# A change to a kernel

A Trainium2 kernel in raw Bass. Each change is traced through the code before it is run; then its result is given, and at the end why.

## The inputs

From the reference program:

~~~python
kernel_name = 'mk_vit_tower_postln_d1_tok_img768_r4_e30c38'
~~~

The reference program's inputs, by name, type and shape:

~~~text
x: float32 [16, 3, 96, 96]
L0_tok_W_emb: float32 [768, 192]
L0_tok_b_emb: float32 [192]
L0_tok_pos_embedding: float32 [1, 37, 192]
L0_tok_cls_token: float32 [1, 1, 192]
L0_attn_Wq: float32 [12, 192, 16]
L0_attn_Wk: float32 [12, 192, 16]
L0_attn_Wv: float32 [12, 192, 16]
L0_attn_bq: float32 [12, 16]
L0_attn_bk: float32 [12, 16]
L0_attn_bv: float32 [12, 16]
L0_attn_Wo: float32 [192, 192]
L0_attn_bo: float32 [192]
L0_ffn_Wr: float32 [192, 8]
L0_ffn_br: float32 [8]
L0_ffn_Wgu: float32 [8, 192, 384]
L0_ffn_bgu: float32 [8, 384]
L0_ffn_Wd: float32 [8, 192, 192]
L0_ffn_bd: float32 [8, 192]
~~~

## The kernel

This version passes the check below. Parts that the changes do not touch are left out, as marked.

~~~python
from contextlib import ExitStack
import concourse.bass as bass
from concourse import mybir
F32 = mybir.dt.float32
F32R = mybir.dt.float32r
BF16 = mybir.dt.bfloat16
U32 = mybir.dt.uint32
ALU = mybir.AluOpType
ACT = mybir.ActivationFunctionType
AX_X = mybir.AxisListType.X
P = 128
IMAGES, SEQ, D = 16, 37, 192
TOKENS = IMAGES * SEQ
HALF = TOKENS // 2
DB = D - P
PATCH_DIM = 768
CHUNKS = PATCH_DIM // P
HEADS, HD = 12, 16
PAIRS, MEMBERS = IMAGES // 2, 2
QG = 3
QH = HEADS // QG
VG = 4
VH = HEADS // VG
VW = 64
PAIR_TOKENS = MEMBERS * SEQ
SCORES = HEADS * SEQ
KEYS = VH * SEQ
EXPERTS, INNER = 8, 192
FT = EXPERTS * INNER // P
TILES = 5
PADDED = TILES * P
LAST = TOKENS - (TILES - 1) * P
PARTS = [(0, 2), (2, 5)]
X_RING = 4
LOTS = 6
TL = FT // LOTS
LOT_GU = TL * P
LOT = 4 * LOT_GU + TL * D
PIECES = 2 * LOTS
PIECE = LOT // 2
STAGES = 4
ATT_SCALE = 0.25
ALPHA, LIMIT, EPS = 1.702, 7.0, 1e-5
MASKED = -1e37
_COLS = [("pos_a", SEQ), ("pos_b", SEQ), ("bemb_a", 1), ("bemb_b", 1), ("cls_a", 1), ("cls_b", 1),
         ("bq", QG), ("bk", QG), ("bv", 2), ("bg", FT), ("bu", FT), ("br", EXPERTS),
         ("wr_a", EXPERTS), ("wr_b", EXPERTS), ("head_mask", QH), ("value_mask", VH * HD),
         ("causal", SEQ), ("ident", P), ("bd", D)]
COL = {}
_at = 0
for _name, _n in _COLS:
    COL[_name] = (_at, _at + _n)
    _at += _n
SMALL = _at
def part_range(part):
    a, b = PARTS[part]
    return a * P, min(b * P, TOKENS) - a * P
def build_program(nc, x_t, w_emb, small, w_qk, w_v, w_o, sel, w_experts, out):
    with ExitStack() as ctx:
        def sb(stack, name, shape, dt=F32):
            return stack.enter_context(nc.sbuf_tensor(name, shape, dt))
        def sem(name):
            return ctx.enter_context(nc.semaphore(name))
        sm = sb(ctx, "sm", [P, SMALL])
        ident_bf = sb(ctx, "ident_bf", [P, P], BF16)
        causal_bf = sb(ctx, "causal_bf", [P, SEQ], BF16)
        bu1 = sb(ctx, "bu1", [P, FT])
        eps = sb(ctx, "eps", [P, 1])
        expert_ids = sb(ctx, "expert_ids", [P, EXPERTS])
        wr_sb = sb(ctx, "wr_sb", [P, 2, 2, EXPERTS], F32R)
        bd_hi = sb(ctx, "bd_hi", [P, D], F32R)
        bd_lo = sb(ctx, "bd_lo", [P, D], F32R)
# ... lines 73 to 97 left out
        with ExitStack() as early:
# ... lines 99 to 104 left out
            wqk_raw = sb(early, "wqk_raw", [P, 2, 2, D])
            wv_raw = sb(early, "wv_raw", [P, 2, D])
        experts_hi = sb(ctx, "experts_hi", [P, LOTS, LOT], F32R)
        experts_lo = sb(ctx, "experts_lo", [P, LOTS, LOT], F32R)
        ctx_t = sb(ctx, "ctx_t", [P, 2, PADDED])
        with ExitStack() as att:
            keys = sb(att, "keys", [P, QG, PAIRS, QH, SEQ])
            values = sb(att, "values", [KEYS, MEMBERS, PAIRS, VG, VW])
            queries = sb(att, "queries", [P, QG, PAIRS, PAIR_TOKENS])
            rep = [sb(att, f"rep_{n}", [P, IMAGES, VH, SEQ], F32R) for n in ("ahi", "alo", "bst")]
            wv_hi = sb(att, "wv_hi", [P, 2, D], F32R)
            wv_lo = sb(att, "wv_lo", [P, 2, D], F32R)
            with ExitStack() as proj:
                wqk_hi = sb(proj, "wqk_hi", [P, 2, 2, QG, 3 * DB], F32R)
                wqk_lo = sb(proj, "wqk_lo", [P, 2, 2, QG, 3 * DB], F32R)
                h_ahi = sb(proj, "h_ahi", [P, TOKENS], F32R)
                h_alo = sb(proj, "h_alo", [P, TOKENS], F32R)
                h_bst = sb(proj, "h_bst", [P, TOKENS], F32R)
                all_keys = sb(proj, "all_keys", [P, 2, PAIRS, SEQ])
            shifted = sb(att, "shifted", [PAIR_TOKENS, 2, SCORES])
            expd = sb(att, "expd", [PAIR_TOKENS, 2, SCORES])
            probs = sb(att, "probs", [PAIR_TOKENS, 2, SCORES])
            probs_t = sb(att, "probs_t", [KEYS, 2, VG, PAIR_TOKENS])
            top_score = sb(att, "top_score", [PAIR_TOKENS, 2, HEADS])
            prob_sum = sb(att, "prob_sum", [PAIR_TOKENS, 2, HEADS])
            prob_inv = sb(att, "prob_inv", [PAIR_TOKENS, 2, HEADS])
            NMAX = part_range(1)[1]
            GU_RING, RING = 5, 5
            gate = sb(att, "gate", [P, GU_RING, NMAX])
            up = sb(att, "up", [P, GU_RING, NMAX])
        sig = sb(ctx, "sig", [P, RING, NMAX])
# ... lines 136 to 143 left out
        bank = [ctx.enter_context(nc.psum_tensor(f"bank{i}", [P, 512], F32)) for i in range(8)]
        x_in = [sem(f"x_in{c}") for c in range(CHUNKS)]
        we_first_in, we_in, small_in, wqk_in, wv_in, wo_in, sel_in = (
            sem(n) for n in ("we_first_in", "we_in", "small_in", "wqk_in", "wv_in", "wo_in", "sel_in"))
        stage_in = [sem(f"stage_in{i}") for i in range(PIECES)]
        out_done = [sem(f"out_done{i}") for i in range(3)]
        shift2_done, last_done = sem("shift2_done"), sem("last_done")
        warm_done = sem("warm_done")
        zeros_done = sem("zeros_done")
        zero_fill = sem("zero_fill")
        pool_zero = sem("pool_zero")
        prep_done = sem("prep_done")
        x_hi_done, x_lo_done = sem("x_hi_done"), sem("x_lo_done")
        we_hi_done, we_lo_done = sem("we_hi_done"), sem("we_lo_done")
        emb_chunk, emb_done = sem("emb_chunk"), sem("emb_done")
        res_b_part, res_done, h_hi_done, h_lo_done = sem("res_b_part"), sem("res_done"), sem("h_hi_done"), sem("h_lo_done")
        wqk_hi_done, wqk_lo_done = sem("wqk_hi_done"), sem("wqk_lo_done")
        qk_ps, q_done, k_done, all_keys_done = (sem(n) for n in ("qk_ps", "q_done", "k_done", "all_keys_done"))
        rep_done, v_ps, v_done = sem("rep_done"), sem("v_ps"), sem("v_done")
        scores_ps, top_done, shift_done, exp_done = (
            sem(n) for n in ("scores_ps", "top_done", "shift_done", "exp_done"))
        sum_done, inv_done, probs_done = sem("sum_done"), sem("inv_done"), sem("probs_done")
        probs_ps, probs_t_done, ctx_ps, ctx_done = (
            sem(n) for n in ("probs_ps", "probs_t_done", "ctx_ps", "ctx_done"))
        y_ps, stats_done, mv_done, std_done, rstd_done, h1_done = (
            sem(n) for n in ("y_ps", "stats_done", "mv_done", "std_done", "rstd_done", "h1_done"))
        h1t_ps, h1_hi_done, h1_lo_done = sem("h1t_ps"), sem("h1_hi_done"), sem("h1_lo_done")
        logit_ps, router, share_done, route_done = (
            sem(n) for n in ("logit_ps", "router", "share_done", "route_done"))
        route_ps, route_hi_done, route_lo_done = (
            sem(n) for n in ("route_ps", "route_hi_done", "route_lo_done"))
        split_hi, split_done = sem("split_hi"), sem("split_done")
        wv_hi_done, wv_lo_done, sel_done = sem("wv_hi_done"), sem("wv_lo_done"), sem("sel_done")
        spread_ps, gate_ps, up_ps = sem("spread_ps"), sem("gate_ps"), sem("up_ps")
        spread_done, gate_done, up_done, sig_done = (
            sem(n) for n in ("spread_done", "gate_done", "up_done", "sig_done"))
        sigw_done, glu_done, hid_done = sem("sigw_done"), sem("glu_done"), sem("hid_done")
        hid_hi_done, hid_lo_done, down_ps = sem("hid_hi_done"), sem("hid_lo_done"), sem("down_ps")
        y2_done, stats2_done, mv2_done, std2_done, rstd2_done, result_done = (
            sem(n) for n in ("y2_done", "stats2_done", "mv2_done", "std2_done", "rstd2_done", "result_done"))
        def col(name, rows=P):
            a, b = COL[name]
            return sm[0:rows, a:b]
        units = [(part, t) for part in range(2) for t in range(FT)]
        UNITS = len(units)
        SPREAD = (2, 2, (8, 16))
        HIDDEN = (4, 4, (8, 13, 18))
        LO = (5, 5, (9, 14, 19))
        DOWN = (6, 6, (10, 15, 20))
        def due(u, step):
            lag, first, sooner = step
            def upto(v):
                return min(UNITS, v + 1 - lag + sum(v >= c for c in sooner)) if v >= first else 0
            return range(upto(u - 1), upto(u))
        GLU_ON_DVE = 2
        LAST_STEP = UNITS + DOWN[0] - len(DOWN[2])
        FIRST_PART_DOWN = next(u for u in range(LAST_STEP) if FT - 1 in due(u, DOWN))
        def tiles_down(u):
            return sum(PARTS[part][1] - PARTS[part][0] for part, _ in units[:u + 1])
        def acc(i):
            rows = LAST if i == TILES - 1 else P
            j = i if i < 2 else 0
            return bank[DOWN_BANK[i]][0:rows, j * D:(j + 1) * D]
        def expert_weights(t, half):
            at = (t % TL) * P
            return [slice((2 * r + half) * LOT_GU + at, (2 * r + half) * LOT_GU + at + P) for r in range(2)]
        def down_weights(t):
            at = 4 * LOT_GU + (t % TL) * D
            return slice(at, at + D)
        QK_BANK = (5, 6, 7, 4, 0, 1)
        SCORES_BANK, VALUES_BANK, PROBS_BANK, CTX_BANK = (6, 7), (4, 2), 5, 3
        Y_BANK = (0, 1, 7, 5, 3)
        H1T_BANK = ((2, 0), (5, 7))
        ROUTER_BANK = (4, 5)
        GATE_BANK, UP_BANK = (0, 2), (1, 6)
        DOWN_BANK = (4, 4, 5, 7, 4)
        def spread_bank(u):
            return 7 if 3 <= u < FT and u % 2 else 3
        WARM_UP = 9
        POSITIONS = 16
        PREP = 21
        def slots(t, half):
            return t.rearrange("d (m p k) -> d p m k", m=MEMBERS, p=PAIRS)[:, 4 * half:4 * half + 4]
        def qk_bank(g, w):
            return bank[QK_BANK[2 * g + 1 - w]][:, 0:HALF].rearrange("d (p k) -> d p k", p=PAIRS)
        def by_pair(t):
            return t.rearrange("d (p m k) -> d p m k", p=PAIRS // 2, m=MEMBERS)
        block = ctx.enter_context(nc.Block())
        @block.sync
        def _(sp):
            sp.dma_start(we_raw[:, 0, :], w_emb[:, 0, :]).then_inc(we_first_in, 16)
            for c in range(CHUNKS):
                sp.dma_start(x_raw[:, c, :], x_t[:, c, :]).then_inc(x_in[c], 16)
                if c == 0:
                    sp.dma_start(we_raw[:, 1:, :], w_emb[:, 1:, :]).then_inc(we_in, 16)
            sp.dma_start(wqk_raw[:], w_qk).then_inc(wqk_in, 16)
            sp.dma_start(sm[:], small).then_inc(small_in, 16)
            sp.dma_start(wv_raw[:], w_v).then_inc(wv_in, 16)
            sp.dma_start(sel_raw[:], sel).then_inc(sel_in, 16)
            for k in range(PIECES):
# ... lines 244 to 249 left out
            def store(n, a, b):
                sp.dma_start(out[a * P:b * P, :].rearrange("(i t) d -> t i d", t=P), result[:, a:b, :])\
                    .then_inc(out_done[n], 16)
# ... lines 253 to 261 left out
        def _(pool):
            pool.memset(wqk_hi[:].bitcast(F32), 0.0).then_inc(pool_zero, 1)
            for c in range(CHUNKS):
                pool.wait_ge(we_first_in if c == 0 else we_in, 16)
                pool.tensor_scalar(we_sb[:, c, 0:D], we_raw[:, c, :], 1.0, 1.0, ALU.mult, ALU.mult)\
                    .then_inc(we_hi_done, 1)
                pool.wait_ge(we_hi_done, c + 1)
                pool.tensor_tensor(we_sb[:, c, 2 * P:3 * P], we_raw[:, c, 0:P], we_sb[:, c, 0:P].bitcast(F32),
                                   ALU.subtract).then_inc(we_lo_done, 1)
                pool.tensor_tensor(we_sb[:, c, D:2 * P], we_raw[:, c, P:D], we_sb[:, c, P:D].bitcast(F32),
                                   ALU.subtract).then_inc(we_lo_done, 1)
            pool.wait_ge(wqk_in, 16)
            pool.wait_ge(pool_zero, 1)
            pool.wait_ge(zero_fill, 1)
            for r in range(2):
                for w in range(2):
                    dst = wqk_hi[:, w, r, :, DB:2 * DB]
                    src = wqk_raw[:, w, r, :].rearrange("p (g c) -> p g c", g=QG)
                    pool.tensor_scalar(dst, src, 1.0, 1.0, ALU.mult, ALU.mult).then_inc(wqk_hi_done, 1)
                    pool.wait_ge(wqk_hi_done, 2 * r + w + 1)
                    pool.tensor_tensor(wqk_lo[:, w, r, :, DB:2 * DB], src, dst.bitcast(F32),
                                       ALU.subtract).then_inc(wqk_lo_done, 1)
            pool.memset(queries[:], 0.0).then_inc(pool_zero, 1)
            needs = ((2, 0), (2, 2), (4, 4))
            for dst, src, (hi, lo) in zip(rep, (h_ahi, h_alo, h_bst), needs):
# ... lines 287 to 290 left out
                pool.tensor_scalar(dst[:], view.unsqueeze(2).broadcast_to([P, IMAGES, VH, SEQ]), 1.0, 1.0,
                                   ALU.mult, ALU.mult).then_inc(rep_done, 1)
            pool.memset(sel_sb[:].bitcast(F32), 0.0).then_inc(pool_zero, 1)
            pool.wait_ge(sel_in, 16)
            pool.wait_ge(pool_zero, 3)
            pool.tensor_scalar(sel_sb[0:40, :], sel_raw[:], 1.0, 1.0, ALU.mult, ALU.mult).then_inc(sel_done, 1)
            pool.memset(ctx_t[:, :, TOKENS:PADDED], 0.0).then_inc(pool_zero, 1)
            pool.wait_ge(emb_done, 4)
            pool.wait_ge(wqk_lo_done, 4)
            pool.wait_ge(wv_lo_done, 1)
            pool.wait_ge(sel_done, 1)
            def split_lo(k):
                lot, cols = k // 2, slice(k % 2 * PIECE, (k % 2 + 1) * PIECE)
                pool.wait_ge(split_hi, k + 1)
                pool.tensor_tensor(experts_lo[:, lot, cols], stage[:, k % STAGES, :],
                                   experts_hi[:, lot, cols].bitcast(F32), ALU.subtract).then_inc(split_done, 1)
            split_lo(0)
            split_lo(1)
            for p in range(PAIRS):
# ... lines 310 to 313 left out
                pool.tensor_tensor(
                    probs[:, p % 2, :].rearrange("q (h k) -> q h k", h=HEADS),
                    expd[:, p % 2, :].rearrange("q (h k) -> q h k", h=HEADS),
                    prob_inv[:, p % 2, :].unsqueeze(2).broadcast_to([PAIR_TOKENS, HEADS, SEQ]),
                    ALU.mult).then_inc(probs_done, 1)
                if p < PAIRS - 2:
                    split_lo(p + 2)
# ... lines 321 to 339 left out
        def _(act):
            def deviations(*tiles):
                for i in tiles:
                    act.wait_ge(mv_done, i + 1)
                    act.activation(std[:, i:i + 1], mv[:, i, 1:2], ACT.Sqrt, bias=eps[:]).then_inc(std_done, 1)
            def h1_rounded(part):
                c0 = PARTS[part][0] * P
                n = (PARTS[part][1] - PARTS[part][0]) * P
                bank_a, bank_b = H1T_BANK[part]
                act.wait_ge(h1t_ps, 2 * part + 1)
                act.activation(h1_ahi[:, c0:c0 + n], bank[bank_a][:, 0:n], ACT.Copy).then_inc(h1_hi_done, 1)
                act.wait_ge(h1t_ps, 2 * part + 2)
                act.activation(h1_bst[0:DB, c0:c0 + n], bank[bank_b][0:DB, 0:n], ACT.Copy)\
                    .then_inc(h1_hi_done, 1)
            def shares(part):
                a, b = PARTS[part]
                act.wait_ge(router, 6 * part + 5)
                for k, sign in ((0, 1.0), (1, -1.0)):
                    act.activation(share[:, k, a:b], gap[:, a:b], ACT.Sigmoid, scale=sign).then_inc(share_done, 1)
            def route_rounded(part):
                a, b = PARTS[part]
                act.wait_ge(route_ps, part + 1)
                act.activation(route_st[0:EXPERTS, a * P:b * P],
                               bank[ROUTER_BANK[part]][0:EXPERTS, 0:(b - a) * P],
                               ACT.Copy).then_inc(route_hi_done, 1)
            act.wait_ge(prep_done, 1)
            act.activation(warm[:], eps[:], ACT.Exp).then_inc(warm_done, 1)
            for c in range(CHUNKS):
                act.wait_ge(x_in[c], 16)
                if c >= X_RING:
                    act.wait_ge(emb_chunk, c - X_RING + 1)
                act.activation(x_hi[:, c % X_RING, :], x_raw[:, c, :], ACT.Copy).then_inc(x_hi_done, 1)
            act.wait_ge(wv_in, 16)
            act.activation(wv_hi[:], wv_raw[:], ACT.Copy).then_inc(wv_hi_done, 1)
            for n in range(4):
                half, res, dst = n % 2, (res_a[:], res_b[0:DB, :])[n // 2], (h_ahi[:], h_bst[0:DB, :])[n // 2]
                cols = slice(half * HALF, (half + 1) * HALF)
                act.wait_ge(res_done, n + 1)
                act.activation(slots(dst, half), by_pair(res[:, cols]), ACT.Copy).then_inc(h_hi_done, 1)
            def split_hi_piece(k):
                lot, cols = k // 2, slice(k % 2 * PIECE, (k % 2 + 1) * PIECE)
                act.wait_ge(stage_in[k], 16)
                act.activation(experts_hi[:, lot, cols], stage[:, k % STAGES, :], ACT.Copy).then_inc(split_hi, 1)
            act.wait_ge(emb_done, 4)
            split_hi_piece(0)
            split_hi_piece(1)
            act.wait_ge(pool_zero, 2)
            for g in range(QG):
                act.wait_ge(qk_ps, 2 * g + 1)
                if g >= 2:
                    act.wait_ge(k_done, QH * (g - 1))
                act.activation(all_keys[:, g % 2], qk_bank(g, 1), ACT.Identity,
                               bias=sm[:, COL["bk"][0] + g:COL["bk"][0] + g + 1]).then_inc(all_keys_done, 1)
                act.wait_ge(qk_ps, 2 * g + 2)
                src = qk_bank(g, 0)
                for m in range(MEMBERS):
                    rows = slice(m * DB, (m + 1) * DB)
                    act.activation(queries[rows, g, :, m * SEQ:(m + 1) * SEQ], src[rows], ACT.Identity,
                                   bias=sm[rows, COL["bq"][0] + g:COL["bq"][0] + g + 1]).then_inc(q_done, 1)
            for p in range(PAIRS + 3):
                if p < PAIRS:
                    act.wait_ge(shift_done, p + 1)
                    if p >= 2:
                        act.wait_ge(probs_done, p - 1)
                    act.activation(expd[:, p % 2, :], shifted[:, p % 2, :], ACT.Exp, scale=ATT_SCALE)\
                        .then_inc(exp_done, 1)
                if 2 <= p < PAIRS + 2 and p != PAIRS:
# ... lines 407 to 410 left out
                    act.activation(probs_t[:, q % 2].rearrange("k g q -> k (g q)"),
                                   bank[PROBS_BANK][0:KEYS, 0:VG * PAIR_TOKENS], ACT.Copy)\
                        .then_inc(probs_t_done, 1)
                if p >= 3 and p != PAIRS:
                    q = p - 3
                    act.wait_ge(ctx_ps, q + 1)
                    for c in range(2):
                        act.activation(ctx_t[:, c, q * PAIR_TOKENS:(q + 1) * PAIR_TOKENS],
                                       bank[CTX_BANK][:, c * PAIR_TOKENS:(c + 1) * PAIR_TOKENS], ACT.Identity,
                                       bias=sm[:, COL["bv"][0] + c:COL["bv"][0] + c + 1]).then_inc(ctx_done, 1)
                if p < PAIRS - 1:
                    split_hi_piece(p + 2)
# ... lines 423 to 435 left out
            def hidden_hi(u):
                n = part_range(units[u][0])[1]
                r = u % RING
                act.wait_ge(hid_done, u + 1)
                if u >= RING:
                    act.wait_ge(down_ps, tiles_down(u - RING))
                act.activation(hid_hi[:, r, 0:n], hid[:, r, 0:n], ACT.Copy).then_inc(hid_hi_done, 1)
            for u in range(LAST_STEP):
                if u < UNITS:
# ... lines 445 to 462 left out
                for v in due(u, HIDDEN):
                    if v == UNITS - 2:
                        act.wait_ge(mv2_done, 2)
                        act.activation(std[:, 0:2], mv[:, 0:2, 1], ACT.Sqrt, bias=eps[:]).then_inc(std2_done, 1)
                    hidden_hi(v)
                if u == 3:
# ... lines 469 to 471 left out
            act.wait_ge(mv2_done, TILES)
            act.activation(std[:, 2:TILES], mv[:, 2:TILES, 1], ACT.Sqrt, bias=eps[:]).then_inc(std2_done, 1)
            i = TILES - 1
            act.wait_ge(shift2_done, 1)
            act.activation(result[0:LAST, i, :], acc(i), ACT.Identity, bias=shift2[0:LAST, :],
                           scale=rstd[0:LAST, i:i + 1]).then_inc(last_done, 1)
        @block.vector
        def _(dve):
            dve.memset(zeros_bf[:], 0.0).then_inc(zeros_done, 1)
            dve.memset(eps[:], EPS).then_inc(prep_done, 1)
            dve.memset(route_st[:].bitcast(F32), 0.0).then_inc(prep_done, 1)
            dve.memset(res_a[:, TOKENS:PADDED], 0.0).then_inc(prep_done, 1)
            dve.memset(res_b[:], 0.0).then_inc(prep_done, 1)
            for e in range(EXPERTS):
                dve.memset(expert_ids[:, e:e + 1], float(e)).then_inc(prep_done, 1)
            dve.memset(wqk_lo[:].bitcast(F32), 0.0).then_inc(zero_fill, 1)
            for c in range(CHUNKS):
                dve.wait_ge(x_hi_done, c + 1)
                if c >= X_RING:
                    dve.wait_ge(emb_chunk, c - X_RING + 1)
                dve.tensor_tensor(x_lo[:, c % X_RING, :], x_raw[:, c, :], x_hi[:, c % X_RING, :].bitcast(F32),
                                  ALU.subtract).then_inc(x_lo_done, 1)
            dve.wait_ge(small_in, 16)
            for part, rows in (("a", P), ("b", DB)):
                pos, bias, cls = (col(f"{n}_{part}", rows) for n in ("pos", "bemb", "cls"))
                dve.tensor_scalar(pos[:, 1:SEQ], pos[:, 1:SEQ], bias, None, ALU.add).then_inc(prep_done, 1)
                dve.tensor_scalar(pos[:, 0:1], pos[:, 0:1], cls, None, ALU.add).then_inc(prep_done, 1)
            dve.wait_ge(prep_done, POSITIONS)
            def embedded(n):
                half, res, rows, part = n % 2, (res_a[:], res_b[0:DB, :])[n // 2], (P, DB)[n // 2], "ab"[n // 2]
                dve.wait_ge(emb_done, n + 1)
                dve.tensor_tensor(
                    res[:, half * HALF:(half + 1) * HALF].rearrange("d (b k) -> d b k", k=SEQ),
                    bank[n][0:rows, 0:HALF].rearrange("d (b k) -> d b k", k=SEQ),
                    col(f"pos_{part}", rows).unsqueeze(1).broadcast_to([rows, IMAGES // 2, SEQ]),
                    ALU.add).then_inc(res_done if n < 2 else res_b_part, 1)
                if n >= 2:
                    dve.wait_ge(res_b_part, n - 1)
                    dve.tensor_tensor(res[:, half * HALF:(half + 1) * HALF],
                                      res[:, half * HALF:(half + 1) * HALF], bank[n][DB:P, 0:HALF], ALU.add)\
                        .then_inc(res_done, 1)
            def rests(n):
                half, res = n % 2, (res_a[:], res_b[0:DB, :])[n // 2]
                hi, lo = ((h_ahi[:], h_alo[:]), (h_bst[0:DB, :], h_bst[DB:P, :]))[n // 2]
                dve.wait_ge(res_done, n + 1)
                dve.wait_ge(h_hi_done, n + 1)
                dve.tensor_tensor(slots(lo, half), by_pair(res[:, half * HALF:(half + 1) * HALF]),
                                  slots(hi.bitcast(F32), half), ALU.subtract).then_inc(h_lo_done, 1)
            for n in range(5):
                if n < 4:
                    embedded(n)
                if n >= 1:
                    rests(n - 1)
            dve.wait_ge(wv_hi_done, 1)
            dve.tensor_tensor(wv_lo[:], wv_raw[:], wv_hi[:].bitcast(F32), ALU.subtract)\
                .then_inc(wv_lo_done, 1)
            dve.memset(values[:, :, :, :, VH * HD:VW], 0.0).then_inc(zero_fill, 1)
            dve.tensor_copy(ident_bf[:], col("ident")).then_inc(prep_done, 1)
            dve.tensor_copy(causal_bf[:], col("causal")).then_inc(prep_done, 1)
            dve.tensor_scalar(bu1[:], col("bu"), 1.0, None, ALU.add).then_inc(prep_done, 1)
            wr = sm[:, COL["wr_a"][0]:COL["wr_b"][1]].rearrange("d (r e) -> d r e", r=2)
            dve.tensor_copy(wr_sb[:, :, 0], wr).then_inc(prep_done, 1)
            dve.tensor_copy(bd_hi[:], col("bd")).then_inc(prep_done, 1)
            dve.wait_ge(prep_done, PREP)
            dve.tensor_tensor(wr_sb[:, :, 1], wr, wr_sb[:, :, 0].bitcast(F32), ALU.subtract).then_inc(prep_done, 1)
            dve.tensor_tensor(bd_lo[:], col("bd"), bd_hi[:].bitcast(F32), ALU.subtract)\
                .then_inc(prep_done, 1)
            for g in range(QG):
                dve.wait_ge(all_keys_done, g + 1)
                for h in range(QH):
                    keep = sm[:, COL["head_mask"][0] + h:COL["head_mask"][0] + h + 1]
                    dve.tensor_scalar(keys[:, g, :, h, :], all_keys[:, g % 2], keep, None, ALU.mult)\
                        .then_inc(k_done, 1)
            def value_rows(p):
                dve.wait_ge(v_ps, p + 1)
                if p == 0:
                    dve.wait_ge(zero_fill, 2)
                src = bank[VALUES_BANK[p % 2]][0:KEYS, 0:MEMBERS * D].rearrange("k (s c) -> k s c", c=VH * HD)
                keep = col("value_mask", KEYS).unsqueeze(1).broadcast_to([KEYS, MEMBERS * VG, VH * HD])
                dst = values[:, :, p, :, 0:VH * HD]
                dve.tensor_tensor(dst, src.rearrange("k (m g) c -> k m g c", m=MEMBERS),
                                  keep.rearrange("k (m g) c -> k m g c", m=MEMBERS), ALU.mult)\
                    .then_inc(v_done, 1)
            def by_head(t):
                return t.rearrange("q (h k) -> q h k", h=HEADS)
            def pair_step(p):
                if p < PAIRS:
# ... lines 559 to 566 left out
                if p < PAIRS:
# ... lines 568 to 570 left out
                    dve.tensor_tensor(by_head(shifted[:, p % 2, :]), src,
                                      top_score[:, p % 2, :].unsqueeze(2).broadcast_to([PAIR_TOKENS, HEADS, SEQ]),
                                      ALU.subtract).then_inc(shift_done, 1)
                if p >= 1:
                    dve.wait_ge(sum_done, q + 1)
# ... lines 576 to 578 left out
            def norm_stats(i):
                dve.wait_ge(y_ps, i + 1)
                dve.bn_stats(stats[:, i, :], bank[Y_BANK[i]][:, 0:D]).then_inc(stats_done, 1)
                dve.wait_ge(stats_done, i + 1)
                dve.bn_aggr(mv[:, i, :], stats[:, i, :]).then_inc(mv_done, 1)
            def norm_apply(i):
                dve.wait_ge(std_done, i + 1)
                dve.reciprocal(rstd[:, i:i + 1], std[:, i:i + 1]).then_inc(rstd_done, 1)
                dve.wait_ge(rstd_done, i + 1)
                dve.wait_ge(mv_done, i + 1)
                dve.tensor_scalar(h1[:, i, :], bank[Y_BANK[i]][:, 0:D], mv[:, i, 0:1], rstd[:, i:i + 1],
                                  ALU.subtract, ALU.mult).then_inc(h1_done, 1)
            def h1_rests(part):
                c0 = PARTS[part][0] * P
                n = (PARTS[part][1] - PARTS[part][0]) * P
                bank_a, bank_b = H1T_BANK[part]
                dve.wait_ge(h1_hi_done, 2 * part + 1)
                dve.tensor_tensor(h1_alo[:, c0:c0 + n], bank[bank_a][:, 0:n],
                                  h1_ahi[:, c0:c0 + n].bitcast(F32), ALU.subtract).then_inc(h1_lo_done, 1)
                dve.wait_ge(h1_hi_done, 2 * part + 2)
                dve.tensor_tensor(h1_bst[DB:P, c0:c0 + n], bank[bank_b][0:DB, 0:n],
                                  h1_bst[0:DB, c0:c0 + n].bitcast(F32), ALU.subtract).then_inc(h1_lo_done, 1)
            for p in range(PAIRS + 1):
                if p == 0:
# ... lines 603 to 659 left out
            def share_out(part):
# ... lines 661 to 664 left out
                for k in range(2):
                    ins = dve.tensor_tensor(pick[:, k, a:b, :], pick[:, k, a:b, :],
                                            share[:, k, a:b].unsqueeze(2).broadcast_to([P, n, EXPERTS]),
                                            ALU.mult)
                ins.then_inc(route_done, 1)
                dve.wait_ge(route_done, 3 * part + 2)
                dve.tensor_tensor(route[:, a:b, :], pick[:, 0, a:b, :], pick[:, 1, a:b, :], ALU.add)\
                    .then_inc(route_done, 1)
            def route_rests(part):
                a, b = PARTS[part]
                dve.wait_ge(route_hi_done, part + 1)
                dve.tensor_tensor(route_st[32:40, a * P:b * P], bank[ROUTER_BANK[part]][0:EXPERTS, 0:(b - a) * P],
                                  route_st[0:EXPERTS, a * P:b * P].bitcast(F32), ALU.subtract)\
                    .then_inc(route_lo_done, 1)
            def gates(u):
                part, t = units[u]
                n = part_range(part)[1]
                r = u % GU_RING
                dve.wait_ge(gate_ps, u + 1)
                if u >= GU_RING:
                    dve.wait_ge(glu_done, u - GU_RING + 1)
                dve.tensor_scalar(gate[:, r, 0:n], bank[GATE_BANK[u % 2]][:, 0:n],
                                  sm[:, COL["bg"][0] + t:COL["bg"][0] + t + 1], LIMIT, ALU.add, ALU.min)\
                    .then_inc(gate_done, 1)
                dve.wait_ge(up_ps, u + 1)
                if u >= GU_RING:
                    dve.wait_ge(hid_done, u - GU_RING + 1)
                dve.tensor_scalar(up[:, r, 0:n], bank[UP_BANK[u % 2]][:, 0:n], bu1[:, t:t + 1], LIMIT + 1.0,
                                  ALU.add, ALU.min).then_inc(up_done, 1)
            def hidden(u):
                n = part_range(units[u][0])[1]
                r = u % RING
                if u >= UNITS - GLU_ON_DVE:
                    dve.wait_ge(sigw_done, u + 1)
                    dve.wait_ge(hid_done, u - RING + 1)
                    dve.tensor_tensor(glu[:, r, 0:n], sig_w[:, r, 0:n], gate[:, u % GU_RING, 0:n], ALU.mult)\
                        .then_inc(glu_done, 1)
                dve.wait_ge(glu_done, u + 1)
# ... lines 703 to 706 left out
                dve.scalar_tensor_tensor(out=hid[:, r, 0:n], in0=up[:, u % GU_RING, 0:n], scalar=1.0 - LIMIT,
                                         in1=glu[:, r, 0:n], op0=ALU.max, op1=ALU.mult).then_inc(hid_done, 1)
            def hidden_lo(u):
                n = part_range(units[u][0])[1]
                r = u % RING
                dve.wait_ge(hid_hi_done, u + 1)
                if u >= RING:
                    dve.wait_ge(down_ps, tiles_down(u - RING))
                dve.tensor_tensor(hid_lo[:, r, 0:n], hid[:, r, 0:n], hid_hi[:, r, 0:n].bitcast(F32),
                                  ALU.subtract).then_inc(hid_lo_done, 1)
            def sum_h1(i):
                dve.wait_ge(down_ps, tiles_down(FT - 1))
                dve.tensor_tensor(y2[:, i, :], acc(i), h1[:, i, :], ALU.add).then_inc(y2_done, 1)
            def before_norm(i):
                return y2[:, i, :] if i < 2 else acc(i)
            def sum_stats(*tiles):
                for i in tiles:
                    rows = LAST if i == TILES - 1 else P
                    if i < 2:
                        dve.wait_ge(y2_done, i + 1)
                    else:
                        dve.wait_ge(down_ps, tiles_down(UNITS - 1) - (TILES - 1 - i))
                    dve.bn_stats(stats[0:rows, i, :], before_norm(i)).then_inc(stats2_done, 1)
                for n, i in enumerate(tiles):
                    rows = LAST if i == TILES - 1 else P
                    dve.wait_ge(stats2_done, tiles[0] + n + 1)
                    dve.bn_aggr(mv[0:rows, i, :], stats[0:rows, i, :]).then_inc(mv2_done, 1)
            def results(lot, tiles):
# ... lines 735 to 743 left out
                for i in tiles:
                    rows = LAST if i == TILES - 1 else P
                    dve.tensor_scalar(result[0:rows, i, :], before_norm(i), mv[0:rows, i, 0:1],
                                      rstd[0:rows, i:i + 1], ALU.subtract, ALU.mult).then_inc(result_done, 1)
            norm_stats(2)
            h1_rests(0)
# ... lines 750 to 789 left out
        def _(pe):
# ... lines 791 to 794 left out
            HI_TERMS = ((0, a_hi), (1, a_hi), (2, b_both), (3, b_both), (0, a_lo), (1, a_lo))
            LO_TERMS = ((0, a_hi), (1, a_hi), (2, b_both), (3, b_both))
            def embed(b, w, x, c, start, stop):
                half = b % 2
                return pe.matmul(bank[b][:, 0:HALF], we_sb[:, c, w],
                                 x[:, c % X_RING, half * HALF:(half + 1) * HALF], start=start, stop=stop)
# ... lines 801 to 819 left out
            A_HI, A_LO, B_ALL = ((wqk_hi, 0, h_ahi), (wqk_lo, 0, h_ahi)), ((wqk_hi, 0, h_alo),), \
                ((wqk_hi, 1, h_bst), (wqk_lo, 1, h_bst))
            def query_keys(n, terms):
                g, w = n // 2, 1 - n % 2
                for m in range(MEMBERS):
                    wc = slice(DB - m * DB, DB - m * DB + P)
                    hc = slice(m * HALF, (m + 1) * HALF)
                    for wt, r, h in terms:
                        mm = pe.matmul(bank[QK_BANK[n]][:, 0:HALF], wt[:, w, r, g, wc], h[:, hc],
                                       start=(h is h_ahi and m == 0 and wt is wqk_hi),
                                       stop=(h is h_bst and m == 1 and wt is wqk_lo))
                if h is h_bst:
                    mm.then_inc(qk_ps, 1)
            EARLY = 4
            pe.wait_ge(wqk_lo_done, 2)
# ... lines 835 to 839 left out
                query_keys(n, A_LO)
            pe.wait_ge(wqk_lo_done, 4)
            pe.wait_ge(h_hi_done, 4)
            pe.wait_ge(h_lo_done, 4)
            for n in range(2 * QG):
                if n < EARLY:
                    query_keys(n, B_ALL)
                else:
                    query_keys(n, A_HI + A_LO + B_ALL)
            def scores(p):
                ps = bank[SCORES_BANK[p % 2]]
                if p == 0:
                    pe.wait_ge(prep_done, PREP + 2)
                    pe.wait_ge(q_done, 2 * QG)
                    pe.wait_ge(k_done, QG * QH)
                if p >= 2:
                    pe.wait_ge(shift_done, p - 1)
                pe.matmul(ps[0:PAIR_TOKENS, 0:SCORES].rearrange("q (h k) -> q h k", h=HEADS),
                          ident_bf[0:PAIR_TOKENS, 0:PAIR_TOKENS],
                          causal_bf[0:PAIR_TOKENS, :].unsqueeze(1).broadcast_to([PAIR_TOKENS, HEADS, SEQ]),
                          start=True, stop=False)
                for g in range(QG):
                    mm = pe.matmul(ps[0:PAIR_TOKENS, g * QH * SEQ:(g + 1) * QH * SEQ], queries[:, g, p, :],
                                   keys[:, g, p].rearrange("d h k -> d (h k)"), start=False, stop=(g == QG - 1))
                mm.then_inc(scores_ps, 1)
            def pair_values(p):
                if p == 0:
                    pe.wait_ge(rep_done, 3)
                    pe.wait_ge(wv_lo_done, 1)
                    pe.wait_ge(q_done, 2 * QG - 2)
                if p >= 2:
                    pe.wait_ge(v_done, p - 1)
                for m in range(MEMBERS):
                    terms = ((rep[0], wv_hi, 0), (rep[0], wv_lo, 0), (rep[1], wv_hi, 0),
                             (rep[2], wv_hi, 1), (rep[2], wv_lo, 1))
                    for k, (h, wt, r) in enumerate(terms):
# ... lines 876 to 879 left out
            def turn(p):
                pe.wait_ge(probs_done, p + 1)
                if p >= 1:
                    pe.wait_ge(probs_t_done, p)
                for g in range(VG):
                    mm = pe.transpose(bank[PROBS_BANK][0:KEYS, g * PAIR_TOKENS:(g + 1) * PAIR_TOKENS],
                                      probs[:, p % 2, g * KEYS:(g + 1) * KEYS],
                                      sm[0:PAIR_TOKENS, COL["ident"][0]:COL["ident"][0] + PAIR_TOKENS])
                mm.then_inc(probs_ps, 1)
            def contexts(p):
                pe.wait_ge(probs_t_done, p + 1)
                pe.wait_ge(v_done, p + 1)
                if p >= 1:
                    pe.wait_ge(ctx_done, 2 * p)
                for m in range(MEMBERS):
                    for g in range(VG):
                        r0, c0 = VW * (g % 2), (g // 2) * PAIR_TOKENS + m * SEQ
                        mm = pe.matmul(bank[CTX_BANK][r0:r0 + VW, c0:c0 + SEQ], values[:, m, p, g, :],
                                       probs_t[:, p % 2, g, m * SEQ:(m + 1) * SEQ], start=True, stop=True)
                mm.then_inc(ctx_ps, 1)
            ident = col("ident")
            def project(i):
                cols = slice(i * P, (i + 1) * P)
                y = bank[Y_BANK[i]]
                pe.matmul(y[:, 0:D], ctx_t[:, 0, cols], wo_sb[:, 0, :], start=True, stop=False)
                pe.matmul(y[:, 0:D], ctx_t[:, 1, cols], wo_sb[:, 1, :], start=False, stop=False)
                pe.matmul(y[:, 0:P], res_a[:, cols], ident, start=False, stop=False)
                pe.matmul(y[:, P:D], res_b[:, cols], ident[:, 0:DB], start=False, stop=True)\
                    .then_inc(y_ps, 1)
            def turn_h1(part):
                a, b = PARTS[part]
                pe.wait_ge(h1_done, b)
                for r, (c0, c1) in enumerate(((0, P), (P, D))):
                    for i in range(a, b):
                        mm = pe.transpose(bank[H1T_BANK[part][r]][0:c1 - c0, (i - a) * P:(i - a + 1) * P],
                                          h1[:, i, c0:c1], ident)
                    mm.then_inc(h1t_ps, 1)
            def router_logits(part, tiles):
                a, b = PARTS[part]
                pe.wait_ge(h1_hi_done, 2 * part + 2)
                pe.wait_ge(h1_lo_done, 2 * part + 2)
                if part == 0:
                    pe.wait_ge(v_done, PAIRS)
                for i in tiles:
                    cols = slice(i * P, (i + 1) * P)
                    for k, (h, r) in enumerate(((h1_ahi, 0), (h1_alo, 0), (h1_bst, 1))):
                        mm = pe.matmul(bank[ROUTER_BANK[part]][:, (i - a) * 2 * EXPERTS:(i - a + 1) * 2 * EXPERTS],
                                       h[:, cols], wr_sb[:, r].rearrange("d s e -> d (s e)"),
                                       start=(k == 0), stop=(k == 2))
                if tiles[-1] == b - 1:
                    mm.then_inc(logit_ps, 1)
            def gate_up(u):
                part, t = units[u]
                t0, n = part_range(part)
                lot = t // TL
                if t == 0:
# ... lines 936 to 948 left out
            def routes(part):
                a, b = PARTS[part]
                pe.wait_ge(route_done, 3 * part + 3)
                for i in range(a, b):
                    mm = pe.transpose(bank[ROUTER_BANK[part]][0:EXPERTS, (i - a) * P:(i - a + 1) * P],
                                      route[:, i, :], ident)
                mm.then_inc(route_ps, 1)
            def spreads(u):
                part, t = units[u]
                t0, n = part_range(part)
                if t == 0:
                    pe.wait_ge(route_lo_done, part + 1)
                if u == 3:
                    pe.wait_ge(h1_lo_done, 4)
                before = [v for v in range(u) if spread_bank(v) == spread_bank(u)]
                if before:
                    pe.wait_ge(spread_done, before[-1] + 1)
                pe.matmul(bank[spread_bank(u)][:, 0:n], sel_sb[:, t * P:(t + 1) * P], route_st[:, t0:t0 + n],
                          start=True, stop=True).then_inc(spread_ps, 1)
# ... lines 968 to 1034 left out
_OUTS = [((TOKENS, D), "float32")]
def kernel(**inputs):
# ... lines 1037 to 1048 left out
    def a_b(w):
        return np.stack([w[:P], np.concatenate([w[P:], w[P:]])], axis=1)
    def flat(w):
        return w.transpose(1, 0, 2).reshape(D, HEADS * HD)
# ... lines 1053 to 1065 left out
    def put(name, a):
        c0, c1 = COL[name]
        small[:a.shape[0], c0:c1] = a.reshape(a.shape[0], -1)
# ... lines 1069 to 1080 left out
    wr = a_b(f["L0_ffn_Wr"])
# ... lines 1082 to 1085 left out
    keys = np.arange(KEYS)
# ... lines 1087 to 1090 left out
    bd = np.zeros((40, D), np.float32)
# ... lines 1092 to 1102 left out
    def lots(w):
        return w.reshape(P, LOTS, -1)
# ... lines 1105 to 1108 left out
    for name, a in (("x_t", x_t), ("w_emb", w_emb), ("small", small), ("w_qk", w_qk), ("w_v", w_v),
                    ("w_o", wo), ("sel", sel), ("w_experts", w_experts)):
        arrays[name] = np.ascontiguousarray(a)
        args.append(nc.dram_tensor(name, a.shape, mybir.dt.from_np(a.dtype), kind="ExternalInput").ap())
    args.append(nc.dram_tensor("out_0", (TOKENS, D), F32, kind="ExternalOutput").ap())
# ... lines 1114 to 1117 left out
~~~

## The check

Each version is built for the chip and then run in the instruction-level simulator with its race detector on. The run must end, and the outputs must be finite and agree with the reference within bounds. A version can fail by a data race, a semaphore race, a deadlock, NaN or inf, wrong values, a read of memory that it has not written, or a refusal by the build. The simulator fills memory that was never written with NaN and refuses most reads of bytes that still belong to an earlier tile.

## Change 1, to the kernel above

~~~diff
--- before.py
+++ after.py
@@ -120,7 +120,7 @@
                 h_ahi = sb(proj, "h_ahi", [P, TOKENS], F32R)
                 h_alo = sb(proj, "h_alo", [P, TOKENS], F32R)
                 h_bst = sb(proj, "h_bst", [P, TOKENS], F32R)
-                all_keys = sb(proj, "all_keys", [P, 2, PAIRS, SEQ])
+                key_bias = sb(proj, "key_bias", [P, QG, QH])
             shifted = sb(att, "shifted", [PAIR_TOKENS, 2, SCORES])
             expd = sb(att, "expd", [PAIR_TOKENS, 2, SCORES])
             probs = sb(att, "probs", [PAIR_TOKENS, 2, SCORES])
@@ -153,12 +153,14 @@
         zero_fill = sem("zero_fill")
         pool_zero = sem("pool_zero")
         prep_done = sem("prep_done")
+        const_done, const_hi_done, const_lo_done, key_bias_done, bu1_done = (
+            sem(n) for n in ("const_done", "const_hi_done", "const_lo_done", "key_bias_done", "bu1_done"))
         x_hi_done, x_lo_done = sem("x_hi_done"), sem("x_lo_done")
         we_hi_done, we_lo_done = sem("we_hi_done"), sem("we_lo_done")
         emb_chunk, emb_done = sem("emb_chunk"), sem("emb_done")
         res_b_part, res_done, h_hi_done, h_lo_done = sem("res_b_part"), sem("res_done"), sem("h_hi_done"), sem("h_lo_done")
         wqk_hi_done, wqk_lo_done = sem("wqk_hi_done"), sem("wqk_lo_done")
-        qk_ps, q_done, k_done, all_keys_done = (sem(n) for n in ("qk_ps", "q_done", "k_done", "all_keys_done"))
+        qk_ps, q_done, k_done, k_act_done = (sem(n) for n in ("qk_ps", "q_done", "k_done", "k_act_done"))
         rep_done, v_ps, v_done = sem("rep_done"), sem("v_ps"), sem("v_done")
         scores_ps, top_done, shift_done, exp_done = (
             sem(n) for n in ("scores_ps", "top_done", "shift_done", "exp_done"))
@@ -190,6 +192,9 @@
         HIDDEN = (4, 4, (8, 13, 18))
         LO = (5, 5, (9, 14, 19))
         DOWN = (6, 6, (10, 15, 20))
+        def router_weights():
+            return sm[:, COL["wr_a"][0]:COL["wr_b"][1]].rearrange("d (r e) -> d r e", r=2)
+        KEYS_ON_ACT = 1
         def due(u, step):
             lag, first, sooner = step
             def upto(v):
@@ -221,7 +226,6 @@
             return 7 if 3 <= u < FT and u % 2 else 3
         WARM_UP = 9
         POSITIONS = 16
-        PREP = 21
         def slots(t, half):
             return t.rearrange("d (m p k) -> d p m k", m=MEMBERS, p=PAIRS)[:, 4 * half:4 * half + 4]
         def qk_bank(g, w):
@@ -369,8 +373,14 @@
                 if c >= X_RING:
                     act.wait_ge(emb_chunk, c - X_RING + 1)
                 act.activation(x_hi[:, c % X_RING, :], x_raw[:, c, :], ACT.Copy).then_inc(x_hi_done, 1)
+            act.wait_ge(small_in, 16)
+            act.activation(wr_sb[:, :, 0], router_weights(), ACT.Copy).then_inc(const_hi_done, 1)
+            act.activation(bd_hi[:], col("bd"), ACT.Copy).then_inc(const_hi_done, 1)
+            act.activation(bu1[:], col("bu"), ACT.Copy, bias=1.0).then_inc(bu1_done, 1)
             act.wait_ge(wv_in, 16)
             act.activation(wv_hi[:], wv_raw[:], ACT.Copy).then_inc(wv_hi_done, 1)
+            act.activation(ident_bf[:], col("ident"), ACT.Copy).then_inc(const_done, 1)
+            act.activation(causal_bf[:], col("causal"), ACT.Copy).then_inc(const_done, 1)
             for n in range(4):
                 half, res, dst = n % 2, (res_a[:], res_b[0:DB, :])[n // 2], (h_ahi[:], h_bst[0:DB, :])[n // 2]
                 cols = slice(half * HALF, (half + 1) * HALF)
@@ -386,10 +396,12 @@
             act.wait_ge(pool_zero, 2)
             for g in range(QG):
                 act.wait_ge(qk_ps, 2 * g + 1)
-                if g >= 2:
-                    act.wait_ge(k_done, QH * (g - 1))
-                act.activation(all_keys[:, g % 2], qk_bank(g, 1), ACT.Identity,
-                               bias=sm[:, COL["bk"][0] + g:COL["bk"][0] + g + 1]).then_inc(all_keys_done, 1)
+                if g == 0:
+                    act.wait_ge(key_bias_done, QG)
+                for h in range(QH - KEYS_ON_ACT, QH):
+                    keep = sm[:, COL["head_mask"][0] + h:COL["head_mask"][0] + h + 1]
+                    act.activation(keys[:, g, :, h, :], qk_bank(g, 1), ACT.Identity,
+                                   bias=key_bias[:, g, h:h + 1], scale=keep).then_inc(k_act_done, 1)
                 act.wait_ge(qk_ps, 2 * g + 2)
                 src = qk_bank(g, 0)
                 for m in range(MEMBERS):
@@ -485,6 +497,7 @@
             for e in range(EXPERTS):
                 dve.memset(expert_ids[:, e:e + 1], float(e)).then_inc(prep_done, 1)
             dve.memset(wqk_lo[:].bitcast(F32), 0.0).then_inc(zero_fill, 1)
+            dve.memset(values[:, :, :, :, VH * HD:VW], 0.0).then_inc(zero_fill, 1)
             for c in range(CHUNKS):
                 dve.wait_ge(x_hi_done, c + 1)
                 if c >= X_RING:
@@ -496,6 +509,15 @@
                 pos, bias, cls = (col(f"{n}_{part}", rows) for n in ("pos", "bemb", "cls"))
                 dve.tensor_scalar(pos[:, 1:SEQ], pos[:, 1:SEQ], bias, None, ALU.add).then_inc(prep_done, 1)
                 dve.tensor_scalar(pos[:, 0:1], pos[:, 0:1], cls, None, ALU.add).then_inc(prep_done, 1)
+            for g in range(QG):
+                dve.tensor_scalar(key_bias[:, g, :], col("head_mask"), sm[:, COL["bk"][0] + g:COL["bk"][0] + g + 1],
+                                  None, ALU.mult).then_inc(key_bias_done, 1)
+            dve.wait_ge(const_hi_done, 2)
+            dve.tensor_tensor(wr_sb[:, :, 1], router_weights(), wr_sb[:, :, 0].bitcast(F32), ALU.subtract)\
+                .then_inc(const_lo_done, 1)
+            dve.tensor_tensor(bd_lo[:], col("bd"), bd_hi[:].bitcast(F32), ALU.subtract).then_inc(const_lo_done, 1)
+            dve.wait_ge(wv_hi_done, 1)
+            dve.tensor_tensor(wv_lo[:], wv_raw[:], wv_hi[:].bitcast(F32), ALU.subtract).then_inc(wv_lo_done, 1)
             dve.wait_ge(prep_done, POSITIONS)
             def embedded(n):
                 half, res, rows, part = n % 2, (res_a[:], res_b[0:DB, :])[n // 2], (P, DB)[n // 2], "ab"[n // 2]
@@ -522,25 +544,12 @@
                     embedded(n)
                 if n >= 1:
                     rests(n - 1)
-            dve.wait_ge(wv_hi_done, 1)
-            dve.tensor_tensor(wv_lo[:], wv_raw[:], wv_hi[:].bitcast(F32), ALU.subtract)\
-                .then_inc(wv_lo_done, 1)
-            dve.memset(values[:, :, :, :, VH * HD:VW], 0.0).then_inc(zero_fill, 1)
-            dve.tensor_copy(ident_bf[:], col("ident")).then_inc(prep_done, 1)
-            dve.tensor_copy(causal_bf[:], col("causal")).then_inc(prep_done, 1)
-            dve.tensor_scalar(bu1[:], col("bu"), 1.0, None, ALU.add).then_inc(prep_done, 1)
-            wr = sm[:, COL["wr_a"][0]:COL["wr_b"][1]].rearrange("d (r e) -> d r e", r=2)
-            dve.tensor_copy(wr_sb[:, :, 0], wr).then_inc(prep_done, 1)
-            dve.tensor_copy(bd_hi[:], col("bd")).then_inc(prep_done, 1)
-            dve.wait_ge(prep_done, PREP)
-            dve.tensor_tensor(wr_sb[:, :, 1], wr, wr_sb[:, :, 0].bitcast(F32), ALU.subtract).then_inc(prep_done, 1)
-            dve.tensor_tensor(bd_lo[:], col("bd"), bd_hi[:].bitcast(F32), ALU.subtract)\
-                .then_inc(prep_done, 1)
             for g in range(QG):
-                dve.wait_ge(all_keys_done, g + 1)
-                for h in range(QH):
+                dve.wait_ge(qk_ps, 2 * g + 1)
+                bias = sm[:, COL["bk"][0] + g:COL["bk"][0] + g + 1]
+                for h in range(QH - KEYS_ON_ACT):
                     keep = sm[:, COL["head_mask"][0] + h:COL["head_mask"][0] + h + 1]
-                    dve.tensor_scalar(keys[:, g, :, h, :], all_keys[:, g % 2], keep, None, ALU.mult)\
+                    dve.tensor_scalar(keys[:, g, :, h, :], qk_bank(g, 1), bias, keep, ALU.add, ALU.mult)\
                         .then_inc(k_done, 1)
             def value_rows(p):
                 dve.wait_ge(v_ps, p + 1)
@@ -678,6 +687,8 @@
                     .then_inc(route_lo_done, 1)
             def gates(u):
                 part, t = units[u]
+                if u == 0:
+                    dve.wait_ge(bu1_done, 1)
                 n = part_range(part)[1]
                 r = u % GU_RING
                 dve.wait_ge(gate_ps, u + 1)
@@ -849,9 +860,10 @@
             def scores(p):
                 ps = bank[SCORES_BANK[p % 2]]
                 if p == 0:
-                    pe.wait_ge(prep_done, PREP + 2)
+                    pe.wait_ge(const_done, 2)
                     pe.wait_ge(q_done, 2 * QG)
-                    pe.wait_ge(k_done, QG * QH)
+                    pe.wait_ge(k_done, QG * (QH - KEYS_ON_ACT))
+                    pe.wait_ge(k_act_done, QG * KEYS_ON_ACT)
                 if p >= 2:
                     pe.wait_ge(shift_done, p - 1)
                 pe.matmul(ps[0:PAIR_TOKENS, 0:SCORES].rearrange("q (h k) -> q h k", h=HEADS),
@@ -920,6 +932,7 @@
                 pe.wait_ge(h1_lo_done, 2 * part + 2)
                 if part == 0:
                     pe.wait_ge(v_done, PAIRS)
+                    pe.wait_ge(const_lo_done, 2)
                 for i in tiles:
                     cols = slice(i * P, (i + 1) * P)
                     for k, (h, r) in enumerate(((h1_ahi, 0), (h1_alo, 0), (h1_bst, 1))):
~~~

### Trace

1. The diff, hunk by hunk.
- Buffers: `all_keys` [P,2,8,37] leaves `proj`; `key_bias` [P,3,4] takes its place.
- Semaphores: adds `const_done`, `const_hi_done`, `const_lo_done`, `key_bias_done`, `bu1_done`, `k_act_done`; drops `all_keys_done`.
- Helpers: `router_weights()` and `KEYS_ON_ACT = 1` arrive; `PREP = 21` goes.
- ACT: waits `small_in`, then makes `wr_sb[:, :, 0]`, `bd_hi`, `bu1`, `ident_bf`, `causal_bf`.
- ACT key loop: head h=3 goes from `qk_bank(g, 1)` straight into `keys`.
- DVE: `values` memset moves to the start; `key_bias`, the two const lows and `wv_lo` come before `embedded`; the old block goes.
- DVE key loop: heads 0 to 2 read `qk_bank(g, 1)` directly.
- `gates(0)` waits `bu1_done`; PE `scores(0)` and `router_logits` get new waits.

2. Does the earlier `values` memset hit buffers of `early`, whose space is reused? LOT = 4·256+2·192 = 1408, so `experts_hi` and `experts_lo` take 6·1408·4 = 33792 bytes each, 67584 together. `ctx_t` adds 5120 and `keys` 14208, so `values` starts 86912 bytes above the base of `early`. Most shapes in `early` are left out. Sizes implied by their uses: `x_raw` 14208, `x_hi` and `x_lo` 9472 each, `we_raw` 4608, `we_sb` 9216, `wqk_raw` 3072, `wv_raw` 1536, in all 51584. Even with 6144 for `sel_raw` that is 57728, far below 86912. The memset lands clear of them, and so does the earlier `wv_lo`, which lies higher still.

3. `zero_fill` counts: the `wqk_lo` memset makes 1, `values` makes 2, both still on DVE in that order. Pool's `pool.wait_ge(zero_fill, 1)` needs the first, and `dve.wait_ge(zero_fill, 2)` in `value_rows` needs the second. The meaning of each value is unchanged.

4. Does `key_bias` share bytes with something live? In `proj`, `wqk_hi` and `wqk_lo` take 18432 and the three h tensors 7104, so it sits at 25536..25584. The tensors after `proj` start at its base: `shifted` 3552, `expd` 7104, `probs` 10656, `probs_t` 13024, three small ones 13312, `gate` 20032, `up` to 26752. `up` slot 4 (25408..26752) covers it. That slot is first written in `gates(4)`, far downstream of `k_act_done`, which PE takes before `scores(0)`. The order holds, and the footprint shrinks.

5. Who writes `key_bias` before ACT reads it? DVE writes three rows [P,4] after `dve.wait_ge(small_in, 16)`, and ACT has `act.wait_ge(key_bias_done, QG)` at g=0, three increments for three. The algebra: ACT gives keep·x + keep·bk; DVE gives (x+bk)·keep. With a 0/1 mask these agree. A pointer scale with Identity already serves the final `result` line, and the Trainium skill allows per-partition pointers for bias and scale.

6. Constants on ACT. `wr_sb[:, :, 0]` and `router_weights()` are both [P,2,8]. ACT waits `small_in` itself, and DVE changes only the pos columns of `sm`, which are disjoint. `bu1` is Copy with bias 1.0: the Trainium skill gives func(scale·in+bias), so bu+1. Its reader in `gates` is held by `bu1_done`. DVE holds `const_hi_done` ≥ 2 before the subtractions, and ACT supplies exactly two.

7. What disappears with `prep_done` ≥ 23 in `scores(0)`? The remaining increments are 4 memsets, 8 expert ids and 4 pos adds, giving 16 = `POSITIONS`. DVE waits for all 16 before `embedded`, so its later `k_done` carries `res_a`, `res_b` and `route_st` to PE. `ident_bf` and `causal_bf` come through `const_done` ≥ 2, which also carries `small_in` for `ident`. `wr_sb` comes through `const_lo_done` ≥ 2, as do `bd_hi` and `bd_lo`; `down` is partly left out, but its inputs descend from the router. A leftover use of `PREP` in an unseen line cannot be judged.

8. Can the moved DVE waits close a cycle? DVE finishes all six `x_lo` chunks, then waits on ACT's two consts and `wv_hi`. ACT reaches these after its x loop, whose `emb_chunk` waits need PE and the `x_lo` that DVE has already issued. `small_in` and `wv_in` are DMAs SP issues with no printed wait ahead of them. After that, ACT waits `res_done` only once `wv_hi` has been issued. No cycle appears.

9. Key counts: `k_done` gets 3·3 = 9 and PE waits `QG * (QH - KEYS_ON_ACT)` = 9; `k_act_done` gets 3 and PE waits 3. Heads 0..2 and 3 fill disjoint bytes of `keys`, so all four heads are written. For g=0,1,2 the key banks are QK_BANK[0], [2], [4] = 5, 7, 0. Their next writers are `turn` in 5, `scores(1)` in 7 and `project(0)` in 0, all behind `scores(0)` and its two waits. `pair_values(0)` writes bank 4, the g=1 query bank, held by `q_done` ≥ 4. The dropped `k_done` wait on ACT guarded `all_keys` slots that no longer exist.

10. Do ACT and DVE now use one bank together? Both start on `qk_ps` ≥ 2g+1: ACT reads head 3 from bank 5 while DVE reads heads 0..2 from bank 5, same 128 partitions, no wait between them. The same happens in 7 and 0. The Trainium skill's PSUM page says two engines on one bank and quadrant at once collide, reads against reads included. On silicon this is a real hazard. No byte is written there meanwhile: PE has finished that bank, since `qk_ps` rides on the group's last matmul. As a data race, which needs a write, two reads do not conflict; whether the check's detector also counts simultaneous reads of a bank is not shown.

11. Operand legality: DVE's key op has one PSUM tensor input and two fp32 pointer scalars from `sm`, output in SBUF. ACT reads [P,8,37] from PSUM into a matching slice. `key_bias` has one tensor and one pointer, both from partition 0. Six more semaphores against one dropped stays below the 256 on the core, of which some are reserved. None of these is refused by a rule at hand.

12. Weighing: writers, counts and aliases close. The riskiest access is the shared read of `qk_bank(g, 1)` by ACT and DVE; its write side is closed by `wait_ge(qk_ps, 2 * g + 1)` on both engines and its reuse by the `k_done` and `k_act_done` waits in `scores(0)`. The forecast is a pass, with a bank conflict on those paired reads as the main way it could fail.

Verdict before the run: it passes the check (chance of passing: 64 in 100).

### Result

The version failed with a data race.

~~~text
PsumBankConflict: PSUM bank conflict (core 0): Activation READ(bank5) and the earlier DVE READ(bank5) both use PSUM bank 5, partitions 0-31, and nothing orders them: the earlier instruction is DVE instruction #44 and engine Activation is only synchronized with DVE instructions through #41.
Prior Instruction I-811 : DVE TensorScalarPtr out=[dt.float32@keys_set+74:[[3552, 128], [148, 8], [1, 37]]] in=[dt.float32@bank5_set:[[512, 128], [1, 296]], dt.float32@sm_set+81:[[543, 128], [1, 1]], dt.float32@sm_set+136:[[543, 128], [1, 1]]] op0=AluOpType.add reverse0=False op1=AluOpType.mult reverse1=False apply_transpose=False is_tensor_scalar_addr=False is_scalar_tensor_tensor=False is_tensor_tensor_scan=False negate_second_output=False  update:S[k_done]++1
Current Instruction I-408 : ACT Activation wait:S[key_bias_done]>=3 out=[dt.float32@keys_set+111:[[3552, 128], [148, 8], [1, 37]]] in=[dt.float32@bank5_set:[[512, 128], [1, 296]], dt.float32@key_bias_set+3:[[12, 128], [1, 1]], dt.float32@sm_set+137:[[543, 128], [1, 1]], 0] func=ActivationFunctionType.Identity  update:S[k_act_done]++1
~~~

## Trying a fix

Step 10 found this. Bank 5 is `qk_bank(0, 1)`: DVE I-811 and ACT I-408 read it, with ACT synchronized only through DVE #41, not #44. Banks 7 and 0 pair up likewise. DVE needs a wait on ACT's `k_act_done` for each g.

~~~diff
--- before.py
+++ after.py
@@ -547,4 +547,5 @@
             for g in range(QG):
                 dve.wait_ge(qk_ps, 2 * g + 1)
+                dve.wait_ge(k_act_done, (g + 1) * KEYS_ON_ACT)
                 bias = sm[:, COL["bk"][0] + g:COL["bk"][0] + g + 1]
                 for h in range(QH - KEYS_ON_ACT):
~~~

ACT's head-3 read of banks 5, 7 and 0 now ends before DVE's three reads of the same bank. Counts 1, 2 and 3 match one ACT increment per g. ACT's printed key loop waits only on PE and on `key_bias_done`, which DVE issues earlier, so no cycle shows. Later PE writes stay behind both counts in `scores(0)`. The remaining risk is a second fault in the moved constants or in left-out lines. Chance of passing: 86 in 100.

The patched version passed the check.

The run confirms that ordering the engines' reads of the key banks removes the conflict and that the moved constants pass; the patched version was not run on a chip. The patch cures the fault and keeps the split of heads. It gives up the overlap of ACT's and DVE's reads within one g. The reverse order, ACT waiting for `k_done` ≥ 3·(g+1) before its own read, would by the printed lines order the same pairs; it was not run.

## Why change 1 failed

The deciding rule is the simulator's bank rule, which agrees with the Trainium skill's PSUM page: two engines on one bank and quadrant collide, reads against reads included. A chip may be harmed too: that page measures wrong data and status 1004 when such reads overlap.

The original kernel was protected because only ACT read the key bank, into `all_keys`; DVE read that SBUF copy after `all_keys_done`.

The trace in hindsight. Step 10 described the exact pair, then let it go with "As a data race, which needs a write, two reads do not conflict". That byte-level definition was assumed. The PSUM page cited in the same step counts reads against reads. Step 12 closed only "its write side" and "its reuse", and still forecast a pass, though it named a bank conflict on the paired reads as the main way to fail.

The printed lines were enough: two identical `qk_ps` waits, one bank expression, and no `k_done` or `k_act_done` wait between the engines.

Step 9 treats the dropped `k_done` wait and `all_keys` only as slot reuse. It misses that the copy also kept DVE off the bank. The byte sums in step 4 and the counts in step 9 hold.

To carry over. When a change removes an SBUF copy so that a second engine reads PSUM directly, check that a wait orders the two engines on every shared bank and quadrant. Two reads count as a conflict, and a shared wait on the producer does not order the readers.
